# A change to a kernel

A Trainium2 kernel in raw Bass. Each change is traced through the code before it is run; then its result is given, and at the end why.

## The inputs

The reference program's inputs, by name, type and shape:

~~~text
x: float32 [3327, 256]
adj: int32 [3327, 3327]
L0_gnn_W: float32 [256, 256]
L0_gnn_r: float32 [512, 1]
L0_ffn_gate_w: float32 [256, 8]
L0_ffn_gate_b: float32 [8]
L0_ffn_W1: float32 [8, 256, 512]
L0_ffn_b1: float32 [8, 512]
L0_ffn_W2: float32 [8, 512, 256]
L0_ffn_b2: float32 [8, 256]
L1_gnn_weight: float32 [256, 256]
L1_gnn_weight_u: float32 [4, 64, 1]
L1_gnn_weight_v: float32 [4, 64, 1]
L1_gnn_bias: float32 [1, 256]
L1_gnn_proj_w: float32 [256, 256]
L1_gnn_proj_b: float32 [256]
L1_ffn_Wr: float32 [256, 8]
L1_ffn_br: float32 [8]
L1_ffn_ln_g: float32 [8, 256]
L1_ffn_ln_b: float32 [8, 256]
L1_ffn_W1: float32 [8, 256, 1024]
L1_ffn_b1: float32 [8, 1024]
L1_ffn_W2: float32 [8, 1024, 256]
L1_ffn_b2: float32 [8, 256]
~~~

## The kernel

This version passes the check below. Parts that the changes do not touch are left out, as marked.

~~~python
from contextlib import ExitStack
import concourse.bass as bass
from concourse import mybir
ALU = mybir.AluOpType
ACT = mybir.ActivationFunctionType
F32 = mybir.dt.float32
BF16 = mybir.dt.bfloat16
U8 = mybir.dt.uint8
I8 = mybir.dt.int8
U32 = mybir.dt.uint32
F8 = mybir.dt.float8e4
F8W = mybir.dt.float8e5
I32 = mybir.dt.int32
AXX = mybir.AxisListType.X
P = 128
NODES = 3327
T = 26
# ... lines 18 to 20 left out
VW = 260
# ... lines 22 to 24 left out
PAIRS = T // 2
# ... lines 26 to 29 left out
V_AT = MASK_AT + MASK_WORDS
# ... lines 31 to 35 left out
def at(start, size):
    return bass.ds(start, size)
class Layer:
    def __init__(self, heads, bins, width):
        self.H = heads
# ... lines 41 to 45 left out
        self.tail = NP - self.blocks * width
# ... lines 47 to 49 left out
def program(nc, x_in, adjT, w0T, w0, r0, w1, w1T, uv1, proj_wT, bias1, proj_b1,
# ... lines 51 to 53 left out
    with ctx:
        def sb(name, shape, dt=F32):
            return ctx.enter_context(nc.sbuf_tensor(name, shape, dt))
        def sem(name):
            held.append(nc.alloc_semaphore(name=name))
            return held[-1]
# ... lines 60 to 66 left out
        X = sb("X", [P, T * D])
        arena = sb("arena", [P, ARENA])
        def words(start, n):
            return arena[:, start:start + n]
        mask = words(MASK_AT, MASK_WORDS).bitcast(U8)
        V = words(V_AT, T * VW)
# ... lines 73 to 88 left out
        d_all = sb("d_all", [P, 4 * T])
        neg_sj = sb("neg_sj", [P, 4 * T])
        far = sb("far", [P, 1])
        is_far = sb("is_far", [P, 1], I32)
        ones = sb("ones", [P, P], BF16)
        earlier = sb("earlier", [P, P], BF16)
# ... lines 95 to 103 left out
        den = sb("den", [P, 16])
        rden = sb("rden", [P, 16])
# ... lines 106 to 117 left out
        def constants_gpsimd(pool):
# ... lines 119 to 126 left out
            pool.memset(earlier[:, :], 1.0).then_inc(tri_base, 1)
# ... lines 128 to 142 left out
        def mask_loads_gpsimd(pool, weights_loaded):
            pool.wait_ge(weights_loaded, 48)
            pool.wait_ge(x_loaded, 32)
            def load(pair, slot):
                for half in range(2):
                    c = 2 * pair + half
                    pool.dma_start(mask[:, at(c * NP, NP)].rearrange("p (a n) -> p a n", a=2),
                                   adjT[at(c * P, P), :].rearrange("p (a n) -> p a n", a=2)
                                   ).then_inc(mask_loaded[slot], 16)
            load(0, 0)
            load(1, 1)
            with pool.Fori(0, PAIRS // 2 - 1) as g:
                for slot in range(2):
                    pool.wait_ge(mask_loaded[slot], 32 * g + 32)
# ... lines 157 to 159 left out
        class Attention:
            def __init__(self, L, tag):
# ... lines 162 to 257 left out
                self.exp_ready = [sem(f"{tag}exp_ready{k}") for k in range(n_exp)]
# ... lines 259 to 284 left out
            def values_vector(self, v):
# ... lines 286 to 293 left out
                if H > 1:
                    v.memset(V.rearrange("p (c n) -> p c n", n=65)[:, :, 64:65], 1.0)
                    v.tensor_tensor(self.pbias[:, 0:D], self.pbias[:, 0:D], self.pbias[:, D:2 * D],
                                    ALU.add).then_inc(self.pb, 1)
# ... lines 298 to 301 left out
                def norm(i, s):
                    t = 2 * i + s
                    v.wait_ge(self.tp_ready[s], i + 1)
                    v.tensor_scalar(self.xn[s], X[:, at(t * D, D)], mv[:, at(t, 1)], rstd[:, at(t, 1)],
                                    ALU.subtract, ALU.mult).then_inc(self.xn_ready[s], 1)
                def keep(i, s):
# ... lines 308 to 310 left out
                    if H > 1:
                        v.tensor_copy(V[:, at(t * VW, VW)].rearrange("p (h n) -> p h n", n=65)[:, :, 0:64],
                                      vb[:, 0:D].rearrange("p (h n) -> p h n", n=64))
                        v.tensor_tensor(X[:, at(t * D, D)], X[:, at(t * D, D)], self.pbias[:, 0:D],
                                        ALU.add).then_inc(self.pb, 1)
# ... lines 316 to 393 left out
            def bins_vector(self, v):
# ... lines 395 to 403 left out
                v.scalar_tensor_tensor(out=top_add[:, 0:H], in0=bin_w[:, 0:H], scalar=0.125, in1=s_min[:, 0:H],
                                       op0=ALU.mult, op1=ALU.add).then_inc(self.bin_steps, 1)
                v.wait_ge(const_ready, CONSTS)
                for h in range(H):
                    v.tensor_scalar(edges[:, h * B:(h + 1) * B], bin_no[:, 0:B], bin_w[:, h:h + 1], s_min[:, h:h + 1],
                                    ALU.mult, ALU.add).then_inc(self.edge_ready, 1)
# ... lines 410 to 417 left out
            def far_vector(self, v):
# ... lines 419 to 421 left out
                v.tensor_tensor(edges[:, 0:H], reach_all[:, 0:H], reach_all[:, H:2 * H], ALU.add).then_inc(st, 1)
# ... lines 423 to 492 left out
            def rows_vector(self, v):
# ... lines 494 to 505 left out
                for h in range(H):
                    v.tensor_reduce(f3[:, h, :], self.cpos.rearrange("p (t h b) -> p h t b", h=H, b=B)[:, h, :, :],
                                    AXX, ALU.add).then_inc(self.found_done, 1)
                v.wait_ge(self.found_done, H)
                for h in range(H):
                    v.tensor_scalar(m_row[:, h * T:(h + 1) * T], found[:, h * T:(h + 1) * T], bin_w[:, h:h + 1],
                                    top_add[:, h:h + 1], ALU.mult, ALU.add).then_inc(self.top_done, 1)
# ... lines 513 to 515 left out
                v.tensor_tensor(m, si, m, ALU.add).then_inc(self.m_steps, 1)
# ... lines 517 to 520 left out
                v.tensor_tensor(q_cols[:, 0:HT], si, found[:, 0:HT], ALU.subtract).then_inc(self.m_steps, 1)
                v.scalar_tensor_tensor(out=q_cols[:, HT:2 * HT], in0=si, scalar=SLOPE, in1=found[:, 0:HT],
                                       op0=ALU.mult, op1=ALU.subtract).then_inc(self.m_steps, 1)
# ... lines 524 to 559 left out
            def attend_scalar(self, a):
                L, H = self.L, self.L.H
                def body(b, bp, r, nt):
                    a.wait_ge(self.rows_loaded[r], 16 * (bp + 1))
                    with a.Fori(0, PAIRS) as i:
                        for s in range(2):
                            for h in range(H):
                                a.wait_ge(self.exp_used[h], b * T + 2 * i + s + 1)
                                a.activation(self.exp_bank[h][:, 0:nt * P], self.rows[r][:, h * L.W:h * L.W + nt * P],
                                             ACT.Exp, bias=s_all[:, at(h * T + 2 * i + s, 1)]
                                             ).then_inc(self.exp_ready[h], 1)
                self.each_block(a, body)
            def attend_vector(self, v):
                L, H, W = self.L, self.L.H, self.L.W
                def body(b, bp, r, nt):
                    w = nt * P
                    rows = self.rows[r]
                    with v.Fori(0, PAIRS) as i:
                        for s in range(2):
                            c = 2 * i + s
                            v.wait_ge(self.prob_used[s], b * PAIRS + i + 1)
                            for h in range(H):
                                v.wait_ge(self.exp_ready[h], b * T + c + 1)
                                v.scalar_tensor_tensor(
                                    out=self.prob[s][:, h * W:h * W + w], in0=rows[:, (H + h) * W:(H + h) * W + w],
                                    scalar=d_all[:, at(h * T + c, 1)], in1=self.exp_bank[h][:, 0:w],
# ... lines 586 to 598 left out
                    for n in range(nt):
                        acc = bank[n][:, 0:H * (L.HD + 1)].rearrange("p (h x) -> p h x", h=H)
                        v.tensor_copy(den[:, n * H:(n + 1) * H], acc[:, :, L.HD]).then_inc(self.b_done, 1)
                    done = b * (self.nt + 2) + nt
                    v.wait_ge(self.b_done, done)
                    v.scalar_tensor_tensor(out=den[:, 0:nt * H], in0=den[:, 0:nt * H], scalar=0.0,
                                           in1=den[:, 0:nt * H], op0=ALU.is_equal, op1=ALU.add
                                           ).then_inc(self.b_done, 1)
                    v.wait_ge(self.b_done, done + 1)
                    v.reciprocal(rden[:, 0:nt * H], den[:, 0:nt * H]).then_inc(self.b_done, 1)
                    v.wait_ge(self.b_done, done + 2)
                    for n in range(nt):
                        t = b * self.nt + n
                        for h in range(H):
                            xh = X[:, at(t * D + h * 64, 64)]
                            last = v.scalar_tensor_tensor(out=xh, in0=bank[n][:, h * 65:h * 65 + 64],
                                                          scalar=rden[:, n * H + h:n * H + h + 1], in1=xh,
                                                          op0=ALU.mult, op1=ALU.add)
                    last.then_inc(self.acc_free, 1)
                    v.wait_ge(self.acc_free, b + 1 + 1)
                    v.sem_inc(self.rows_free[r], 1)
                self.each_block(v, body)
            def attend_tensor(self, pe):
                L, H, W = self.L, self.L.H, self.L.W
                cols = H * (L.HD + 1)
                def body(b, bp, r, nt):
# ... lines 625 to 627 left out
                    with pe.Fori(0, PAIRS) as i:
                        for s in range(2):
                            c = 2 * i + s
                            pe.wait_ge(self.prob_ready[s], b * PAIRS + i + 1)
                            for n in range(nt):
                                for h in range(H):
                                    hw = L.HD + 1
                                    last = pe.matmul(bank[n][:, h * hw:(h + 1) * hw],
                                                     self.prob[s][:, h * W + n * P:h * W + (n + 1) * P],
                                                     V[:, at(c * VW + h * hw, hw)],
# ... lines 638 to 640 left out
            def each_chunk(self, eng, body):
                with eng.Fori(0, T // 4) as i:
# ... lines 643 to 646 left out
            def single_scalar(self, a):
                def body(b, bp, r, nt):
                    a.wait_ge(self.rows_loaded[r], 16 * (bp + 1))
                    def chunk(c, q, i):
                        s, used = q % 2, b * PAIRS + 2 * i + q // 2
                        a.wait_ge(self.exp_used[s], used + 1)
                        a.activation(self.exp_bank[s][:, 0:nt * P], self.rows[r][:, 0:nt * P], ACT.Exp,
                                     bias=s_all[:, at(c, 1)]).then_inc(self.exp_ready[s], 1)
                    self.each_chunk(a, chunk)
                self.each_block(a, body)
            def single_vector(self, v):
                L, W, nt_ = self.L, self.L.W, self.nt
                def larger(b, r, nt, c, q, i):
                    w, s, used = nt * P, q % 2, b * PAIRS + 2 * i + q // 2
                    v.wait_ge(self.prob_used[q], b * (7 - q // 2) + i + 1)
                    v.wait_ge(self.exp_ready[s], used + 1)
                    v.scalar_tensor_tensor(out=self.prob[q][:, 0:w], in0=self.rows[r][:, W:W + w],
                                           scalar=d_all[:, at(c, 1)], in1=self.exp_bank[s][:, 0:w],
# ... lines 665 to 670 left out
                def normalise(b, bp, r, nt):
                    v.wait_ge(self.acc_done[r], bp + 1)
                    for n in range(nt):
                        last = v.reciprocal(rden[:, n:n + 1], bank[3 * r + n][:, D:D + 1])
                    last.then_inc(self.b_done, 1)
                    v.wait_ge(self.b_done, b + 1)
                    for n in range(nt):
                        last = v.tensor_scalar(self.attn_out[:, at((b * nt_ + n) * D, D)], bank[3 * r + n][:, 0:D],
                                               rden[:, n:n + 1], None, ALU.mult)
                    last.then_inc(self.banks_free[r], 1)
                def body(b, bp, r, nt, earlier_block=None):
# ... lines 682 to 685 left out
                    if earlier_block is not None:
                        normalise(*earlier_block)
                    with v.Fori(1, T // 4) as i:
# ... lines 689 to 696 left out
                    v.sem_inc(self.rows_free[r], 1)
                B = L.blocks
                body(0, 0, 0, nt_)
                with v.Fori(0, (B - 2) // 2) as j:
# ... lines 701 to 703 left out
                body(B, B // 2, 0, L.tail // P, (B - 1, B // 2 - 1, 1, nt_))
                normalise(B, B // 2, 0, L.tail // P)
            def single_tensor(self, pe):
                L = self.L
                def body(b, bp, r, nt):
# ... lines 709 to 712 left out
                    def chunk(c, q, i):
                        pe.wait_ge(self.prob_ready[q], b * (7 - q // 2) + i + 1)
                        for n in range(nt):
                            last = pe.matmul(bank[3 * r + n][:, 0:D + 1], self.prob[q][:, n * P:(n + 1) * P],
                                             V[:, at(c * VW, D + 1)], start=False, stop=False,
# ... lines 718 to 728 left out
            def gelu_vector(self, v):
                with v.Fori(0, PAIRS) as i:
                    v.wait_ge(self.out_ready, i + 1)
                    xs = X[:, at(i * 2 * D, 2 * D)]
                    v.tensor_tensor(xs, xs, self.attn_out[:, at(i * 2 * D, 2 * D)], ALU.add
                                    ).then_inc(self.x_added, 1)
            def gelu_sync(self, sp):
                with sp.Fori(0, PAIRS) as i:
                    sp.wait_ge(self.x_added, i + 1)
                    sp.dma_start(xd[at(i * 2 * P, 2 * P), :].rearrange("(t p) d -> p t d", p=P),
                                 X[:, at(i * 2 * D, 2 * D)].rearrange("p (t d) -> p t d", d=D)
                                 ).then_inc(self.x_kept, 16)
                sp.wait_ge(self.x_kept, 16 * PAIRS)
        class Signed:
            W = 512
            NT = W // P
            BLOCKS = NP // W
            STEP = 4
# ... lines 747 to 753 stand in the diff
                k = WORK_AT
                pw = T * 2 * self.KW // 2
                self.parts = [words(k + s * pw, pw).bitcast(BF16) for s in range(2)]
                k += 2 * pw
                self.row = [words(k + r * self.W, self.W) for r in range(2)]
                k += 2 * self.W
                sw = self.STEP * self.W // 4
                self.sign = [words(k + s * sw, sw) for s in range(2)]
                k += 2 * sw
                self.split = []
# ... lines 764 to 772 stand in the diff
                self.exp_sj = neg_sj
# ... lines 774 to 783 stand in the diff
                self.pos_ready = sem(tag + "pos_ready")
                self.steep_ready = sem(tag + "steep_ready")
                self.neg_ready = [sem(f"{tag}neg_ready{s}") for s in range(3)]
# ... lines 787 to 794 stand in the diff
                        body(j, r, self.NT)
                body(self.BLOCKS // 2, 0, self.NT // 2)
            def row_sync(self, sp):
                H = self.H
                flat = qd.rearrange("r p -> (r p)")
                with sp.Fori(0, H) as h:
                    def body(j, r, nt):
                        sp.wait_ge(self.row_used[r], h * (4 - r) + j + 1)
                        sp.dma_start(self.row[r][:, 0:nt * P],
# ... lines 804 to 806 left out
            def sign_scalar(self, a):
                H, W = self.H, self.W
                a.activation(d_all[:, 0:H * T], s_all[:, 0:H * T], ACT.Exp, scale=SLOPE)
                a.activation(self.exp_sj[:, 0:H * T], s_all[:, 0:H * T], ACT.Exp).then_inc(self.exp_ready, 1)
                a.wait_ge(self.row_steps, H + 3)
                a.activation(q_cols[:, 0:2 * H * T], q_cols[:, 0:2 * H * T], ACT.Exp).then_inc(self.exp_ready, 1)
                a.activation(self.steep_sj, s_all[:, 0:H * T], ACT.Copy, scale=STEEP).then_inc(self.steep_ready, 1)
                a.wait_ge(self.steep_ready, 1)
                for h in range(H):
                    def body(j, r, nt, h=h):
                        b = h * 7 + 2 * j + r
                        def step(st, chunks, slot):
                            c = 4 * st
                            if st == 0:
                                a.wait_ge(self.neg_ready[2], b + 1)
                            else:
                                a.wait_ge(self.neg_ready[slot], b * 3 + st // 2 + 1)
                            a.wait_ge(self.pos_ready, b * 7 + max(st - 1, 0) + 1)
                            a.sem_inc(self.waited["a"], 1)
                            for q in range(chunks):
                                last = a.activation(self.sign[slot].bitcast(F8W)[:, q * W:q * W + nt * P],
                                                    self.row[r][:, 0:nt * P], ACT.Sigmoid, scale=STEEP,
                                                    bias=self.steep_sj[:, h * T + c + q:h * T + c + q + 1],
                                                    saturate=False)
                            last.then_inc(self.sign_ready[slot], 1)
                        a.wait_ge(self.row_loaded[r], (h * (4 - r) + j + 1) * 16)
                        for st in range(self.STEPS):
                            step(st, 4, st % 2)
                        step(self.STEPS, 2, 0)
# ... lines 836 to 875 stand in the diff
                si, top, low = s_all[:, HT:2 * HT], m_row[:, 0:HT], found[:, 0:HT]
                for h in range(H):
                    v.tensor_scalar(top[:, h * T:(h + 1) * T], si[:, h * T:(h + 1) * T], reach_all[:, h:h + 1], None,
                                    ALU.add).then_inc(st, 1)
                v.wait_ge(st, H)
                v.scalar_tensor_tensor(out=low, in0=top, scalar=SLOPE, in1=top, op0=ALU.mult, op1=ALU.max
                                       ).then_inc(st, 1)
                v.wait_ge(st, H + 1)
                v.tensor_tensor(q_cols[:, 0:HT], si, low, ALU.subtract).then_inc(st, 1)
# ... lines 885 to 893 stand in the diff
                    w = nt * P // 4
                    def ring(t):
                        return t.bitcast(U32).rearrange("p (q w) -> p q w", w=W // 4)[:, 0:chunks, 0:w]
                    m = m32[:, at(c * NW, chunks * NW)].rearrange("p (q w) -> p q w", w=NW)[:, :, at(k * (W // 4), w)]
                    sg = ring(self.sign[sslot])
                    pos, neg = (ring(t) for t in self.split[slot])
                    v.wait_ge(self.sign_ready[sslot], sn + 1)
                    v.wait_ge(self.split_used[slot], n_slot + 1)
                    v.scalar_tensor_tensor(out=pos, in0=sg, scalar=1, in1=m, op0=ALU.logical_shift_left,
# ... lines 903 to 983 stand in the diff
                                for q in range(4 if st < self.STEPS else 2):
                                    c = st * 4 + q
                                    for n in range(nt):
                                        for kind in range(2):
                                            last = pe.matmul(
                                                bank[r * NT + n][:, kind * KW:(kind + 1) * KW],
                                                self.split[slot][kind].bitcast(F8)[:, q * W + n * P:q * W + (n + 1) * P],
                                                self.parts[p][:, (2 * c + kind) * KW:(2 * c + kind + 1) * KW],
# ... lines 992 to 999 stand in the diff
                self.HC = hidden // P
                self.HB = hidden // 512
                self.W1 = [words(weights_at + s * KC * hidden, KC * hidden) for s in range(2)]
                self.W2 = words(weights_at + E * KC * hidden, E * self.HC * D)
                b1_at = weights_at + E * KC * hidden + E * self.HC * D
                self.b1 = words(b1_at, E * self.HC)
                k = scratch_at
                TE = T * E
# ... lines 1008 to 1027 left out
                self.sums = words(k, T)
# ... lines 1029 to 1039 left out
                self.base = words(k, E)
# ... lines 1041 to 1130 left out
                start_at_one.extend(self.tp_ready + self.xt_ready + self.xn_ready + self.tx_ready + self.xgt_ready
                                    + self.h_ready + self.ht_ready + self.y_ready + self.ry_ready + self.ry_free
                                    + self.hot_used)
            def route_sync(self, sp, gate_w, gate_b, b1m, w2m, total, ln):
# ... lines 1135 to 1137 left out
                if self.second_norm:
                    sp.dma_start(self.ln_g, ln[0]).then_inc(self.lng_loaded, 16)
                    sp.dma_start(self.ln_b, ln[1]).then_inc(self.lng_loaded, 16)
                    sp.dma_start(total[0:NP, :].rearrange("(t p) d -> p t d", p=P),
                                 X[:, :].rearrange("p (t d) -> p t d", d=D)).then_inc(self.x_spilled, 16)
                def load_w2(parts):
                    n = w2m.shape[1] // 8
                    for g in parts:
# ... lines 1146 to 1160 left out
            def route_vector(self, v):
# ... lines 1162 to 1164 left out
                def step(ins):
                    n[0] += 1
                    ins.then_inc(r, 1)
                    v.wait_ge(r, n[0])
                scale = rstd[:, :]
                if self.second_norm:
# ... lines 1171 to 1173 left out
                    v.tensor_scalar(self.scale_x, self.scale_x, EPS, None, ALU.add).then_inc(self.var_ready, 1)
                    v.wait_ge(self.sd_ready, 2)
                    step(v.reciprocal(self.scale_x, self.scale_x))
                    scale = self.scale_x
# ... lines 1178 to 1182 left out
                with v.Fori(0, PAIRS) as i:
                    for s in range(2):
                        t = 2 * i + s
                        v.wait_ge(self.tp_ready[s], i + 1)
                        v.tensor_scalar(self.xn[s], X[:, at(t * D, D)], mv[:, at(t, 1)], rstd[:, at(t, 1)],
                                        ALU.subtract, ALU.mult).then_inc(self.xn_ready[s], 1)
# ... lines 1189 to 1211 left out
                v.tensor_tensor(self.e2, self.top2, self.top1, ALU.subtract).then_inc(self.picked, 1)
                v.tensor_tensor(self.routed, self.pick1, self.pick2, ALU.add).then_inc(self.picked, 1)
# ... lines 1214 to 1283 left out
            def route_scalar(self, a):
# ... lines 1285 to 1292 left out
                def scaled(i):
# ... lines 1294 to 1367 left out
            def tiles_gpsimd(self, pool, total):
# ... lines 1369 to 1374 left out
                for g in range(RUN_TILES):
# ... lines 1376 to 1379 left out
                    if g > 0:
                        pool.wait_ge(self.added, 16 * g)
                        pool.sem_inc(self.ry_free[(g - 1) % 2], 1)
                    pool.indirect_dma_start(total[:, :],
                                            bass.IndirectOffsetOnAxis(ap=slot_row[:, g:g + 1], axis=0),
                                            self.ry[g % 2], None, compute_op=ALU.add).then_inc(self.added, 16)
                pool.wait_ge(self.added, 16 * RUN_TILES)
            def tiles_tensor(self, pe):
                HID, HC = self.HID, self.HC
# ... lines 1389 to 1427 left out
            def tiles_scalar(self, a):
                HC = self.HC
# ... lines 1430 to 1472 left out
        def layer_norm_stats(v, sems, nth=1):
            with v.Fori(0, 2) as half:
# ... lines 1475 to 1477 left out
            v.wait_ge(sems.stat, T * nth)
            st = stats[:, :].rearrange("p (t k) -> p t k", k=6)
            half_sum, half_diff, m2 = mv[:, 0:T], mv[:, T:2 * T], mv[:, 2 * T:3 * T]
            v.tensor_tensor(half_sum, st[:, :, 1], st[:, :, 4], ALU.add).then_inc(sems.aggr, 1)
            v.tensor_tensor(half_diff, st[:, :, 1], st[:, :, 4], ALU.subtract).then_inc(sems.aggr, 1)
            v.tensor_tensor(m2, st[:, :, 2], st[:, :, 5], ALU.add).then_inc(sems.aggr, 1)
            v.wait_ge(sems.aggr, 6 * nth - 3)
# ... lines 1485 to 1487 left out
            v.wait_ge(sems.aggr, 6 * nth - 1)
            v.scalar_tensor_tensor(out=m2, in0=m2, scalar=1.0 / D, in1=half_diff, op0=ALU.mult, op1=ALU.add
                                   ).then_inc(sems.aggr, 1)
            v.wait_ge(sems.aggr, 6 * nth)
            v.tensor_scalar(rstd[:, :], m2, EPS, None, ALU.add).then_inc(sems.var_ready, 1)
            v.wait_ge(sems.sd_ready, nth)
            v.reciprocal(rstd[:, :], rstd[:, :]).then_inc(sems.rstd_ready, 1)
            v.wait_ge(sems.rstd_ready, nth)
        def layer_norm_sqrt(a, sems, nth=1):
            a.wait_ge(sems.var_ready, nth)
# ... lines 1498 to 1501 left out
        def give_ones(eng, sems):
            for free in sems:
                eng.sem_inc(free, 1)
        with nc.Block() as block:
            @block.sync
            def _(sp):
                loads_sync(sp)
                give_ones(sp, a0_ones[0::2])
            @block.scalar
            def _(a):
                A0.values_sync(a)
            @block.tensor
            def _(pe):
                give_ones(pe, a0_ones[1::2])
            @block.gpsimd
            def _(pool):
                constants_gpsimd(pool)
        with nc.Block() as block:
            @block.sync
            def _(sp):
                A0.rows_sync(sp)
            @block.gpsimd
            def _(pool):
                mask_loads_gpsimd(pool, A0.w_loaded)
            @block.vector
            def _(v):
                v.wait_ge(x_loaded, 32)
                A0.values_vector(v)
                A0.reach_vector(v)
                A0.bins_vector(v)
                A0.count_vector(v)
                A0.rows_vector(v)
            @block.scalar
            def _(a):
                A0.values_scalar(a)
                A0.count_scalar(a)
                A0.rows_scalar(a)
            @block.tensor
            def _(pe):
                A0.values_tensor(pe)
                A0.reach_tensor(pe)
                A0.count_tensor(pe)
                A0.rows_tensor(pe)
        X0 = Experts(512, "x0_", V_AT, 38016, False)
        x0_sems, x0_ones = hand_over()
        with nc.Block() as block:
            @block.sync
            def _(sp):
                A0.attend_sync(sp)
                give_ones(sp, x0_ones)
                for t in (xs, xd, out):
                    sp.dma_start(t[NP:NP + P, :], zeros[:, :].bitcast(F32)).then_inc(spare_clean, 16)
                A0.gelu_sync(sp)
                sp.wait_ge(spare_clean, 48)
            @block.vector
            def _(v):
                A0.single_vector(v)
                A0.gelu_vector(v)
            @block.scalar
            def _(a):
                A0.single_scalar(a)
                A0.gelu_scalar(a)
            @block.tensor
            def _(pe):
                A0.single_tensor(pe)
        nc.clear_and_free_semaphores(a0_sems)
        def experts_blocks(X_, total, next_ones, gate_w, gate_b, w1m, b1m, w2m, b2m, ln=None):
            with nc.Block() as block:
                @block.sync
                def _(sp):
                    X_.route_sync(sp, gate_w, gate_b, b1m, w2m, total, ln)
                @block.gpsimd
                def _(pool):
                    X_.route_gpsimd(pool)
                @block.vector
                def _(v):
                    X_.route_vector(v)
                @block.scalar
                def _(a):
                    X_.route_scalar(a)
                @block.tensor
                def _(pe):
                    X_.route_tensor(pe)
            with nc.Block() as block:
                @block.sync
                def _(sp):
                    give_ones(sp, next_ones)
                    X_.tiles_sync(sp, w1m, b1m, b2m)
                @block.gpsimd
                def _(pool):
                    X_.tiles_gpsimd(pool, total)
                @block.vector
                def _(v):
                    X_.tiles_vector(v)
                @block.scalar
                def _(a):
                    X_.tiles_scalar(a)
                @block.tensor
                def _(pe):
                    X_.tiles_tensor(pe)
# ... lines 1602 to 1605 left out
        with nc.Block() as block:
            @block.sync
            def _(sp):
                X0.back_sync(sp)
            @block.vector
            def _(v):
                m32 = words(MASK_AT, MASK_WORDS).bitcast(U32)
                v.tensor_scalar(m32, m32, 3, None, ALU.logical_shift_left)
        nc.clear_and_free_semaphores(x0_sems)
        nc.all_engine_barrier()
        Q1 = Signed(A1, "q1_")
        q1_sems, q1_ones = hand_over()
        with nc.Block() as block:
            @block.sync
            def _(sp):
                give_ones(sp, q1_ones)
                A1.values_sync(sp)
                A1.own_row_sync(sp)
            @block.vector
            def _(v):
                A1.values_vector(v)
                A1.reach_vector(v)
                A1.far_vector(v)
            @block.scalar
            def _(a):
                A1.values_scalar(a)
                A1.own_row_scalar(a)
            @block.tensor
            def _(pe):
                A1.values_tensor(pe)
                A1.reach_tensor(pe)
                A1.own_row_tensor(pe)
        nc.clear_and_free_semaphores(A1.before_attend)
        nc.all_engine_barrier()
        X1 = Experts(1024, "x1_", 0, 40960, True)
        x1_sems, x1_ones = hand_over()
        with nc.Block() as block:
            @block.sync
            def _(sp):
                with sp.If(sp.value_load(is_far[0:1, 0:1], min_val=0, max_val=1) > 0):
                    A1.rows_sync(sp)
                    A1.attend_sync(sp)
# ... lines 1648 to 1657 stand in the diff
                    A1.bins_vector(v)
                    A1.count_vector(v)
                    A1.rows_vector(v)
                    A1.attend_vector(v)
                with v.Else():
                    Q1.split_vector(v)
            @block.scalar
            def _(a):
                with a.If(a.value_load(is_far[0:1, 0:1], min_val=0, max_val=1) > 0):
                    A1.count_scalar(a)
                    A1.rows_scalar(a)
                    A1.attend_scalar(a)
                with a.Else():
                    Q1.sign_scalar(a)
            @block.tensor
            def _(pe):
                with pe.If(pe.value_load(is_far[0:1, 0:1], min_val=0, max_val=1) > 0):
                    A1.count_tensor(pe)
                    A1.rows_tensor(pe)
                    pe.wait_ge(A1.qt_copied, 2)
                    A1.attend_tensor(pe)
                with pe.Else():
                    Q1.products_tensor(pe)
        nc.clear_and_free_semaphores(a1_sems + q1_sems)
        experts_blocks(X1, out, [], gate1, gate_b1, m1w1, m1b1, m1w2, m1b2, (ln_g1, ln_b1))
def kernel(x, adj, L0_gnn_W, L0_gnn_r, L0_ffn_gate_w, L0_ffn_gate_b, L0_ffn_W1, L0_ffn_b1, L0_ffn_W2, L0_ffn_b2,
# ... lines 1684 to 1726 left out
    args = {k: nc.dram_tensor(k, a.shape, mybir.dt.from_np(a.dtype), kind="ExternalInput").ap()
            for k, a in arrays.items()}
    out = nc.dram_tensor("out", (NP + P, D), F32, kind="ExternalOutput").ap()
    qd = nc.dram_tensor("qd", (3 * 4 * T, P), F32, kind="Internal").ap()
    xd = nc.dram_tensor("xd", (NP + P, D), F32, kind="Internal").ap()
    xs = nc.dram_tensor("xs", (NP + P, D), F32, kind="Internal").ap()
# ... lines 1733 to 1735 left out
~~~

## The check

Each version is built for the chip and then run in the instruction-level simulator with its race detector on. The run must end, and the outputs must be finite and agree with the reference within bounds. A version can fail by a data race, a semaphore race, a deadlock, NaN or inf, wrong values, a read of memory that it has not written, or a refusal by the build. The simulator fills memory that was never written with NaN and refuses most reads of bytes that still belong to an earlier tile. The race detector takes semaphore waits and drains, with what follows from them, as order. Queue order serves between TensorE's matmuls and transposes, except in the row-tile case below; on another engine it does not order a compute instruction's write after an earlier compute instruction's read, whatever the distance. It also counts as data races, when nothing orders them, two engines on one PSUM bank and 32-partition quadrant, reads included; two matmuls from different row tiles of one tiling mode into one bank and quadrant; and two Pool instructions in which different Q7 cores both read or both write the same 16 partitions, the cores being counted from each operand's start partition. A wait on an engine's compute instruction covers its earlier compute instructions. Most reads of SBUF or PSUM bytes last written under another tensor's name are refused, padding included.

## Change 1, to the kernel above

~~~diff
--- before.py
+++ after.py
@@ -747,7 +747,6 @@
             STEPS = T // STEP
             HC = 65
             KW = 3 * HC
-            FIRST = 6
             def __init__(self, A, tag):
                 self.A, self.H = A, A.L.H
                 assert self.BLOCKS == 6 and NP - 6 * self.W == self.W // 2 and T == 4 * self.STEPS + 2
@@ -764,9 +763,9 @@
                 for size in (sw, sw, sw // 2):
                     self.split.append([words(k, size), words(k + size, size)])
                     k += 2 * size
-                tw = 2 * 2 * self.HC
-                self.scaled = [words(k + s * tw, tw) for s in range(2)]
-                k += 2 * tw
+                tw = 2 * self.STEP * self.HC
+                self.scaled = words(k, tw)
+                k += tw
                 self.sums = words(k, self.NT * 2 * self.HC)
                 k += self.NT * 2 * self.HC
                 assert k <= ARENA, k
@@ -774,10 +773,8 @@
                 self.steep_sj = m_row[:, 0:self.H * T]
                 self.exp_ready = sem(tag + "exp_ready")
                 self.row_steps = sem(tag + "row_steps")
-                self.scale_steps = [sem(tag + "scale_pool"), sem(tag + "scale_dve")]
-                self.parts_ready = [sem(f"{tag}parts_ready{s}") for s in range(2)]
-                self.first_ready = sem(tag + "first_ready")
-                self.parts_used = [sem(f"{tag}parts_used{s}") for s in range(2)]
+                self.scale_steps = sem(tag + "scale_steps")
+                self.parts_ready = sem(tag + "parts_ready")
                 self.row_loaded = [sem(f"{tag}row_loaded{r}") for r in range(2)]
                 self.row_used = [sem(f"{tag}row_used{r}") for r in range(2)]
                 self.sign_ready = [sem(f"{tag}sign_ready{s}") for s in range(2)]
@@ -787,8 +784,8 @@
                 self.split_used = [sem(f"{tag}split_used{s}") for s in range(3)]
                 self.bank_free = [sem(f"{tag}bank_free{r}") for r in range(2)]
                 self.fold_steps = sem(tag + "fold_steps")
-                self.waited = {e: sem(tag + "waited_" + e) for e in ("a", "dve", "pe", "pool")}
-                start_at_one.extend(self.row_used + [self.pos_ready] + self.neg_ready + self.split_used + self.bank_free)
+                self.waited = {e: sem(tag + "waited_" + e) for e in ("a", "dve", "pe")}
+                start_at_one.extend(self.row_used + [self.pos_ready, self.parts_ready] + self.neg_ready + self.split_used + self.bank_free)
             def each_block(self, eng, body):
                 with eng.Fori(0, self.BLOCKS // 2) as j:
                     for r in range(2):
@@ -836,40 +833,41 @@
                         a.wait_ge(self.sign_ready[0], b * 4 + 4)
                         a.sem_inc(self.row_used[r], 1)
                     self.each_block(a, body)
-            def scale(self, eng, who, h, slot, first, last, before):
-                HC, steps = self.HC, self.scale_steps[who]
-                f = self.scaled[who].rearrange("p (k c x) -> p k c x", k=2, c=2)
-                with eng.Fori(first, last) as i:
-                    done = before + (i - first) * 5
-                    vals = V[:, at(2 * i * VW, 2 * VW)].rearrange("p (c n) -> p c n", c=2)[:, :, h * HC:(h + 1) * HC]
-                    out_ = self.parts[slot][:, at(2 * i * 2 * self.KW, 4 * self.KW)].rearrange(
-                        "p (c k g x) -> p k c g x", c=2, k=2, g=3)
-                    for kind, e in enumerate((self.exp_sj, d_all)):
-                        last_ = eng.tensor_tensor(f[:, kind, :, :], vals,
-                                                  e[:, at(h * T + 2 * i, 2)].rearrange("p (c o) -> p c o", o=1)
-                                                  .to_broadcast([P, 2, HC]), ALU.mult)
-                    last_.then_inc(steps, 1)
-                    eng.wait_ge(steps, done + 1)
-                    for g in range(2):
-                        eng.tensor_copy(out_[:, :, :, g, :], f).then_inc(steps, 1)
-                        eng.wait_ge(steps, done + 2 * g + 2)
-                        if who == 0:
-                            eng.sem_inc(self.waited["pool"], 1)
-                        sub_out = f if g == 0 else out_[:, :, :, 2, :]
-                        eng.tensor_tensor(sub_out, f, out_[:, :, :, g, :], ALU.subtract).then_inc(steps, 1)
-                        eng.wait_ge(steps, done + 2 * g + 3)
-            def scale_gpsimd(self, pool):
-                n = PAIRS - self.FIRST
-                for h in range(self.H):
-                    if h == 0:
-                        pool.wait_ge(self.exp_ready, 2)
-                    if h >= 2:
-                        pool.wait_ge(self.parts_used[h % 2], h // 2)
-                    before = 0 if h == 0 else 5 * (n + (h - 1) * PAIRS)
-                    self.scale(pool, 0, h, h % 2, self.FIRST if h == 0 else 0, PAIRS, before)
-                    total = 5 * (n + h * PAIRS)
-                    pool.wait_ge(self.scale_steps[0], total)
-                    pool.sem_inc(self.parts_ready[h % 2], 1)
+            def part_views(self, h, group, chunks):
+                c0 = group * self.STEP
+                f = self.scaled.rearrange("p (k c x) -> p k c x", k=2, c=self.STEP)[:, :, 0:chunks, :]
+                out_ = self.parts[h % 2][:, at(c0 * 2 * self.KW, chunks * 2 * self.KW)].rearrange(
+                    "p (c k g x) -> p k c g x", c=chunks, k=2, g=3)
+                return c0, h * 7 + group, f, out_
+            def part_scale(self, v, h, group, chunks):
+                c0, nth, f, out_ = self.part_views(h, group, chunks)
+                vals = V[:, at(c0 * VW, chunks * VW)].rearrange("p (c n) -> p c n", c=chunks)[
+                    :, :, h * self.HC:(h + 1) * self.HC]
+                v.wait_ge(self.parts_ready, nth + 1)
+                for kind, e in enumerate((self.exp_sj, d_all)):
+                    last = v.tensor_tensor(f[:, kind, :, :], vals,
+                                           e[:, at(h * T + c0, chunks)].rearrange("p (c o) -> p c o", o=1)
+                                           .to_broadcast([P, chunks, self.HC]), ALU.mult)
+                last.then_inc(self.scale_steps, 1)
+            def part_round(self, v, h, group, chunks, g):
+                _, nth, f, out_ = self.part_views(h, group, chunks)
+                v.wait_ge(self.scale_steps, nth * 4 + 2 * g + 1)
+                v.tensor_copy(out_[:, :, :, g, :], f).then_inc(self.scale_steps, 1)
+            def part_rest(self, v, h, group, chunks):
+                _, nth, f, out_ = self.part_views(h, group, chunks)
+                v.wait_ge(self.scale_steps, nth * 4 + 2)
+                v.tensor_tensor(f, f, out_[:, :, :, 0, :], ALU.subtract).then_inc(self.scale_steps, 1)
+            def part_low(self, v, h, group, chunks):
+                _, nth, f, out_ = self.part_views(h, group, chunks)
+                v.wait_ge(self.scale_steps, nth * 4 + 4)
+                v.sem_inc(self.waited["dve"], 1)
+                v.tensor_tensor(out_[:, :, :, 2, :], f, out_[:, :, :, 1, :], ALU.subtract).then_inc(self.parts_ready, 1)
+            def scale_group(self, v, h, group, chunks):
+                self.part_scale(v, h, group, chunks)
+                self.part_round(v, h, group, chunks, 0)
+                self.part_rest(v, h, group, chunks)
+                self.part_round(v, h, group, chunks, 1)
+                self.part_low(v, h, group, chunks)
             def split_vector(self, v):
                 H, W, NT, HC = self.H, self.W, self.NT, self.HC
                 HT, st = H * T, self.row_steps
@@ -885,9 +883,7 @@
                 v.scalar_tensor_tensor(out=q_cols[:, HT:2 * HT], in0=si, scalar=SLOPE, in1=low, op0=ALU.mult,
                                        op1=ALU.subtract).then_inc(st, 1)
                 v.wait_ge(self.exp_ready, 2)
-                self.scale(v, 1, 0, 0, 0, self.FIRST, 0)
-                v.wait_ge(self.scale_steps[1], 5 * self.FIRST)
-                v.sem_inc(self.first_ready, 1)
+                self.scale_group(v, 0, 0, 4)
                 m32 = words(MASK_AT, MASK_WORDS).bitcast(U32)
                 NW = NP // 4
                 def step(b, k, c, chunks, nt, sslot, sn, slot, n_slot, nth):
@@ -903,81 +899,115 @@
                                            op1=ALU.bitwise_and).then_inc(self.pos_ready, 1)
                     v.scalar_tensor_tensor(out=neg, in0=sg, scalar=0x08080808, in1=m, op0=ALU.bitwise_xor,
                                            op1=ALU.bitwise_and).then_inc(self.neg_ready[slot], 1)
-                def add_parts(h, k, j, r, nt):
-                    base = (h * 7 + k) * 7
-                    st = self.fold_steps
-                    v.wait_ge(self.split_used[2], h * 7 + k + 2)
-                    for n in range(nt):
-                        last = v.tensor_reduce(self.sums[:, n * 2 * HC:(n + 1) * 2 * HC]
+                st_ = self.fold_steps
+                def sums4(nt):
+                    return self.sums[:, 0:nt * 2 * HC].rearrange("p (n k x) -> p n k x", n=nt, k=2)
+                def fold_sum(first, last, h, k, j, r, nt):
+                    if first == 0:
+                        v.wait_ge(self.split_used[2], h * 7 + k + 2)
+                    for n in range(first, min(last, nt)):
+                        done = v.tensor_reduce(self.sums[:, n * 2 * HC:(n + 1) * 2 * HC]
                                                .rearrange("p (k x) -> p k x", k=2),
                                                bank[r * NT + n][:, 0:6 * HC]
                                                .rearrange("p (k g x) -> p k x g", k=2, g=3), AXX, ALU.add)
-                    last.then_inc(st, 1)
-                    v.wait_ge(st, base + 1)
+                        if n == nt - 1:
+                            done.then_inc(st_, 1)
+                def fold_scale(h, k, j, r, nt):
+                    v.wait_ge(st_, (h * 7 + k) * 7 + 1)
                     v.sem_inc(self.bank_free[r], 1)
-                    s4 = self.sums[:, 0:nt * 2 * HC].rearrange("p (n k x) -> p n k x", n=nt, k=2)
                     ac = q_cols[:, 0:2 * H * T].rearrange("p (k q) -> p q k", k=2)[:, at(h * T + k * NT, nt), :]
-                    v.tensor_tensor(s4, s4, ac.rearrange("p n (k o) -> p n k o", o=1).to_broadcast([P, nt, 2, HC]),
-                                    ALU.mult).then_inc(st, 1)
-                def add_output(h, k, j, r, nt):
+                    v.tensor_tensor(sums4(nt), sums4(nt), ac.rearrange("p n (k o) -> p n k o", o=1)
+                                    .to_broadcast([P, nt, 2, HC]), ALU.mult).then_inc(st_, 1)
+                def fold_kinds(h, k, j, r, nt):
+                    s4 = sums4(nt)
+                    v.wait_ge(st_, (h * 7 + k) * 7 + 2)
+                    v.tensor_tensor(s4[:, :, 0, :], s4[:, :, 0, :], s4[:, :, 1, :], ALU.add).then_inc(st_, 1)
+                def fold_den(h, k, j, r, nt):
+                    dn = sums4(nt)[:, :, 0, HC - 1]
+                    v.wait_ge(st_, (h * 7 + k) * 7 + 3)
+                    v.scalar_tensor_tensor(out=den[:, 0:nt], in0=dn, scalar=0.0, in1=dn, op0=ALU.is_equal,
+                                           op1=ALU.add).then_inc(st_, 1)
+                def fold_inverse(h, k, j, r, nt):
+                    v.wait_ge(st_, (h * 7 + k) * 7 + 4)
+                    v.reciprocal(rden[:, 0:nt], den[:, 0:nt]).then_inc(st_, 1)
+                def fold_norm(h, k, j, r, nt):
+                    o = sums4(nt)[:, :, 0, 0:64]
+                    v.wait_ge(st_, (h * 7 + k) * 7 + 5)
+                    v.tensor_tensor(o, o, rden[:, 0:nt].rearrange("p (n o) -> p n o", o=1)
+                                    .to_broadcast([P, nt, 64]), ALU.mult).then_inc(st_, 1)
+                def fold_out(h, k, j, r, nt):
                     base = (h * 7 + k) * 7
-                    st = self.fold_steps
-                    s4 = self.sums[:, 0:nt * 2 * HC].rearrange("p (n k x) -> p n k x", n=nt, k=2)
-                    v.wait_ge(st, base + 2)
-                    v.tensor_tensor(s4[:, :, 0, :], s4[:, :, 0, :], s4[:, :, 1, :], ALU.add).then_inc(st, 1)
-                    v.wait_ge(st, base + 3)
-                    dn = s4[:, :, 0, HC - 1]
-                    v.scalar_tensor_tensor(out=den[:, 0:nt], in0=dn, scalar=0.0, in1=dn, op0=ALU.is_equal,
-                                           op1=ALU.add).then_inc(st, 1)
-                    v.wait_ge(st, base + 4)
-                    v.reciprocal(rden[:, 0:nt], den[:, 0:nt]).then_inc(st, 1)
-                    v.wait_ge(st, base + 5)
-                    o = s4[:, :, 0, 0:64]
-                    v.tensor_tensor(o, o, rden[:, 0:nt].rearrange("p (n o) -> p n o", o=1)
-                                    .to_broadcast([P, nt, 64]), ALU.mult).then_inc(st, 1)
-                    v.wait_ge(st, base + 6)
                     xh = X[:, at(k * NT * D, nt * D)].rearrange("p (n d) -> p n d", d=D)[:, :, at(h * 64, 64)]
-                    v.tensor_tensor(xh, xh, o, ALU.add).then_inc(st, 1)
-                    v.wait_ge(st, base + 7)
+                    v.wait_ge(st_, base + 6)
+                    v.tensor_tensor(xh, xh, sums4(nt)[:, :, 0, 0:64], ALU.add).then_inc(st_, 1)
+                    v.wait_ge(st_, base + 7)
                     v.sem_inc(self.waited["dve"], 1)
-                def block_(h, k, nt, earlier_block=None):
+                def fold(*block):
+                    fold_sum(0, 4, *block)
+                    for f in (fold_scale, fold_kinds, fold_den, fold_inverse, fold_norm, fold_out):
+                        f(*block)
+                def first_block():
+                    for c in range(2):
+                        step(0, 0, 4 * c, 4, NT, c, 0, c, 0, c)
+                        self.scale_group(v, 0, 1 + c, 4)
+                    for c in range(2):
+                        step(0, 0, 8 + 4 * c, 4, NT, c, 1, c, 1, 2 + c)
+                        self.scale_group(v, 0, 3 + c, 4)
+                    for c in range(2):
+                        step(0, 0, 16 + 4 * c, 4, NT, c, 2, c, 2, 4 + c)
+                        self.scale_group(v, 0, 5 + c, 4 - 2 * c)
+                    step(0, 0, T - 2, 2, NT, 0, 3, 2, 0, 6)
+                    self.scale_group(v, 1, 0, 4)
+                def block_(h, k, nt, earlier):
                     b = h * 7 + k
-                    for s in range(2):
-                        step(b, k, 4 * s, 4, nt, s, b * (4 - s), s, b * 3, b * 7 + s)
-                    if earlier_block is not None:
-                        add_parts(*earlier_block)
-                    for s in range(2):
-                        step(b, k, 8 + 4 * s, 4, nt, s, b * (4 - s) + 1, s, b * 3 + 1, b * 7 + 2 + s)
-                    if earlier_block is not None:
-                        add_output(*earlier_block)
-                    for s in range(2):
-                        step(b, k, 16 + 4 * s, 4, nt, s, b * (4 - s) + 2, s, b * 3 + 2, b * 7 + 4 + s)
+                    part = (v, h + 1, k, 4 if nt == NT else 2) if h + 1 < H else None
+                    step(b, k, 0, 4, nt, 0, b * 4, 0, b * 3, b * 7)
+                    step(b, k, 4, 4, nt, 1, b * 3, 1, b * 3, b * 7 + 1)
+                    fold_sum(0, 2, *earlier)
+                    step(b, k, 8, 4, nt, 0, b * 4 + 1, 0, b * 3 + 1, b * 7 + 2)
+                    fold_sum(2, 4, *earlier)
+                    fold_scale(*earlier)
+                    step(b, k, 12, 4, nt, 1, b * 3 + 1, 1, b * 3 + 1, b * 7 + 3)
+                    fold_kinds(*earlier)
+                    if part:
+                        self.part_scale(*part)
+                    fold_den(*earlier)
+                    step(b, k, 16, 4, nt, 0, b * 4 + 2, 0, b * 3 + 2, b * 7 + 4)
+                    fold_inverse(*earlier)
+                    if part:
+                        self.part_round(*part, 0)
+                    fold_norm(*earlier)
+                    step(b, k, 20, 4, nt, 1, b * 3 + 2, 1, b * 3 + 2, b * 7 + 5)
+                    if part:
+                        self.part_rest(*part)
+                    fold_out(*earlier)
                     step(b, k, T - 2, 2, nt, 0, b * 4 + 3, 2, b, b * 7 + 6)
-                with v.Fori(0, H // 2) as hp:
-                    for p in range(2):
-                        h = 2 * hp + p
-                        tail = (6, 3, 0, NT // 2)
-                        block_(h, 0, NT, (h - 1, *tail) if p == 1 else None)
-                        with v.Fori(0, 2) as j:
-                            block_(h, 2 * j + 1, NT, (h, 2 * j, j, 0, NT))
-                            block_(h, 2 * j + 2, NT, (h, 2 * j + 1, j, 1, NT))
-                        block_(h, 5, NT, (h, 4, 2, 0, NT))
-                        block_(h, 6, NT // 2, (h, 5, 2, 1, NT))
-                        if p == 1:
-                            add_parts(h, *tail)
-                            add_output(h, *tail)
+                    if part:
+                        self.part_round(*part, 1)
+                        self.part_low(*part)
+                for h in range(H):
+                    tail = (6, 3, 0, NT // 2)
+                    if h == 0:
+                        first_block()
+                    else:
+                        block_(h, 0, NT, (h - 1, *tail))
+                    with v.Fori(0, 2) as j:
+                        block_(h, 2 * j + 1, NT, (h, 2 * j, j, 0, NT))
+                        block_(h, 2 * j + 2, NT, (h, 2 * j + 1, j, 1, NT))
+                    block_(h, 5, NT, (h, 4, 2, 0, NT))
+                    block_(h, 6, NT // 2, (h, 5, 2, 1, NT))
+                fold(H - 1, *tail)
             def products_tensor(self, pe):
                 H, W, NT, KW = self.H, self.W, self.NT, self.KW
-                pe.wait_ge(self.first_ready, 1)
                 with pe.Fori(0, H // 2) as hp:
                     for p in range(2):
                         h = 2 * hp + p
                         def body(j, r, nt):
                             b = h * 7 + 2 * j + r
                             pe.wait_ge(self.bank_free[r], h * (4 - r) + j + 1)
-                            pe.wait_ge(self.parts_ready[p], hp + 1)
                             for st in range(self.STEPS + 1):
                                 slot, nth = (st % 2, b * 3 + st // 2) if st < self.STEPS else (2, b)
+                                pe.wait_ge(self.parts_ready, h * 7 + st + 2)
                                 pe.wait_ge(self.pos_ready, b * 7 + st + 2)
                                 pe.wait_ge(self.neg_ready[slot], nth + 2)
                                 pe.sem_inc(self.waited["pe"], 1)
@@ -992,8 +1022,6 @@
                                                 start=(c == 0 and kind == 0), stop=False, skip_group_check=True)
                                 last.then_inc(self.split_used[slot], 1)
                         self.each_block(pe, body)
-                        pe.wait_ge(self.split_used[2], h * 7 + 8)
-                        pe.sem_inc(self.parts_used[p], 1)
         class Experts:
             def __init__(self, hidden, tag, weights_at, scratch_at, second_norm):
                 self.HID, self.tag, self.second_norm = hidden, tag, second_norm
@@ -1648,10 +1676,6 @@
                 with sp.Else():
                     Q1.row_sync(sp)
                 give_ones(sp, x1_ones)
-            @block.gpsimd
-            def _(pool):
-                with pool.If(pool.value_load(is_far[0:1, 0:1], min_val=0, max_val=1) < 1):
-                    Q1.scale_gpsimd(pool)
             @block.vector
             def _(v):
                 with v.If(v.value_load(is_far[0:1, 0:1], min_val=0, max_val=1) > 0):
~~~

### Trace

1. The hunks in order.
   - `FIRST` is removed.
   - `self.scaled` becomes one buffer of `2 * STEP * HC` words.
   - `scale_steps` and `parts_ready` become single semaphores. `first_ready` and `parts_used` go.
   - The `"pool"` entry of `waited` goes, and `parts_ready` joins `start_at_one`.
   - `scale` and `scale_gpsimd` are replaced by `part_scale`, `part_round`, `part_rest`, `part_low` and `scale_group`, all on VectorE. They touch `scaled`, `parts[h % 2]`, `V`, `exp_sj` and `d_all`.
   - The prologue now scales group 0 only.
   - `add_parts`/`add_output` become seven `fold_*` pieces (`sums`, `den`, `rden`, `X`, PSUM banks, `fold_steps`, `bank_free`). `first_block` is new, `block_` interleaves differently, and the head loop is a Python loop.
   - TensorE waits `parts_ready` per step, and the waits and increments on `first_ready` and `parts_used` vanish.
   - The gpsimd function of the last attention block goes.

2. Space. Before, `scaled` was two buffers of `2*2*65 = 260` words, 520 in all. Now it is one of `2*4*65 = 520` words. `k` is unchanged after it, so `assert k <= ARENA` sees the same number.

3. Does the `scale_steps` count match its waits? Group `nth = h*7 + group` increments it four times: `part_scale`, `part_round` 0, `part_rest`, `part_round` 1. The waits are `4*nth+1`, `+2`, `+3` and `+4`. For nth = 0 these are 1, 2, 3, 4; for nth = 8 they are 33 to 36. Each instruction waits for the one that produced its operand, as VectorE needs: the Trainium skill's VectorE page says the DRAIN does not make a same-engine read-after-write safe. The next group rewrites `f` only after `v.wait_ge(self.parts_ready, nth + 1)`, which covers the previous `part_low`, the last reader of `f`. Closed.

4. Does `parts_ready` reach every TensorE wait? It starts at 1, and group nth brings it to nth + 2. TensorE waits `h * 7 + st + 2`, which is group st of head h. The last wait is 21 + 6 + 2 = 29, and the final value is 1 + 28 = 29. Group 6 has two chunks, c0 = 24, in `first_block` (`4 - 2 * c` at c = 1) and in `block_` (`4 if nt == NT else 2`). All 26 chunks are written.

5. Can a write to `parts[(h+1) % 2]` overtake TensorE's reads for head h-1? In `block_(h, 0)`, `fold_sum(0, 2, ...)` waits `split_used[2] >= (h-1)*7 + 6 + 2 = 7h + 1`, so every block of head h-1 has finished. The first write to `parts` comes later, in `part_round`. Head 1's group 0, at the end of `first_block`, goes into `parts[1]`, which had no reader. No overlap exists.

6. First block, b = 0. Step 0 and step 1 need `split_used` 1. Between them `scale_group(v, 0, 1, 4)` makes group 1, and group 2 follows step 1. Step 2 waits `split_used[0] >= 2`, meaning TensorE's st = 0. TensorE needs `bank_free[0] >= 1` (initial one), `parts_ready >= 2` (group 0 from the prologue), `pos_ready >= 2` and `neg_ready[0] >= 2`, all available. Step 3 waits for st = 1, which needs group 1, already there. Steps 4 and 5 need groups 2 and 3, also there. Step 6 uses slot 2, count 1. Then `scale_group(v, 1, 0, 4)` waits `parts_ready >= 8`, and 1 + 7 = 8. This block runs through.

7. Fold counts. `fold_sum` increments once, at `n == nt - 1`: for nt = 4 in the second piece, for nt = 2 in the first, where the second piece's `range(2, 2)` is empty. Scale, kinds, den, inverse, norm and out give 2 to 7, matching waits `base + 1` to `base + 7`. `fold_out` waits `base + 7` before the next fold overwrites `sums`, `den` or `rden`. Every block is folded once, the last by `fold(H - 1, *tail)`.

8. Where is `bank_free` now incremented relative to the steps that need TensorE's progress? The increment moved into `fold_scale`, and `block_` runs step 0, step 1, `fold_sum(0, 2)`, the step with c = 8, `fold_sum(2, 4)`, then `fold_scale`. The step with c = 8 has slot 0 and `n_slot = b*3 + 1`, so it waits `split_used[0] >= 3b + 2`. TensorE adds three to that semaphore per block (st = 0, 2, 4) from a start of 1. The wait therefore needs TensorE to finish st = 0 of this same block b.

9. A middle block, b = 1 (h = 0, k = 1). TensorE needs `bank_free[1] >= 1`, which holds at the start because banks 4 to 7 are the other half. It runs st = 0, `split_used[0]` goes from 4 to 5, and VectorE's wait for 5 passes. `fold_scale` of block 0 then raises `bank_free[0]` to 2, in time for k = 2. Consecutive blocks k = 0 to 6 alternate r, so the late increment does no harm within a head.

10. The head boundary, b = 7 (h = 1, k = 0). Block 6 of head 0 is `body(self.BLOCKS // 2, 0, ...)`, so r = 0, and head 1's block 0 also has r = 0. TensorE waits `bank_free[0] >= h*(4 - r) + j + 1 = 1*4 + 0 + 1 = 5`. Starting at 1, folds of k = 0, 2, 4 bring it to 4. The fifth comes only from `fold_scale(0, 6, 3, 0, 2)`, inside `block_(1, 0, ...)`.

11. VectorE in that block: step 0 waits `split_used[0] >= 22`, and 1 + 7*3 = 22 holds. Step 1 waits `split_used[1] >= 22`, which holds. `fold_sum(0, 2)` waits `split_used[2] >= 8`, and 1 + 7 = 8 holds. The c = 8 step then waits `split_used[0] >= 23`. Only TensorE's b = 7, st = 0 can supply it, and TensorE stands at `bank_free[0] >= 5`. `fold_scale` lies behind the waiting step on the same engine. Neither side can move.

12. Could another increment break the cycle? `bank_free` is incremented in the Signed path only by `fold_scale` and once by the ones. After its initial one, `split_used` is incremented only by TensorE in `body`, after its `bank_free` wait. The old code ran `add_parts`, with its `bank_free` increment, before the c = 8 step at odd heads, and folded the tail at the end of odd heads. Both escapes are gone.

13. Anything earlier? The fold reads banks whose matmuls `split_used[2]` has covered, and TensorE returns to them only after `bank_free`, so no bank conflict arises in head 0. The new operands are SBUF views of rank four or less on VectorE, apart from the PSUM input of `tensor_reduce`, which existed before. The path lies under `v.Else()` and depends on `is_far`, whose computation is left out. When that branch is taken, the stop is certain on every schedule.

14. Weighing. The scaling chain, its double buffering and the fold counts hold. The one fault is the circular wait at the start of head 1: VectorE on `split_used[0] >= 23`, TensorE on `bank_free[0] >= 5`. The forecast is a deadlock.

Verdict before the run: it deadlocks (chance of passing: 3 in 100).

### Result

The version deadlocked.

~~~text
DeadlockException: Deadlock detected!
simulate(): machine quiescent with 7 timeline(s) still parked — deadlock:
  Core 0: DVE waits for PE, PE waits for DVE.
  The program has branches, so an instruction said to be still to come may never run.
  Core 0: DVE is stuck at I-6316 (TensorScalarPtr, kernel.py:898): q1_split_used0 (Sem193) is 22 and must be >= 23. PE I-9702 (Matmult, kernel.py:1018) adds 1 on each pass of its loop, and PE is stuck in that loop at I-14012; 17 more instructions would add to it.
  Core 0: PE is stuck at I-14012 (FusedRegOps): q1_bank_free0 (Sem196) is 4 and must be >= 5. DVE I-6319 (EventSemaphore, just before kernel.py:919) would add 1, but comes 2 instructions after I-6316, where DVE is stuck; 9 more instructions would add to it.
  Core 0: PL is stuck at I-11149 (EventSemaphore, just before kernel.py:1705): barrier_Pool_Activation_PE_DVE_SP_gather (Sem96) is 0 and must be >= 4. ACT I-11140 (Drain, just before kernel.py:1526) would add 1, but comes 370 instructions after I-8596, where ACT is stuck; 11 more instructions would add to it.
  Core 0: ACT is stuck at I-8596 (RegisterAlu, just before kernel.py:824): q1_neg_ready0 (Sem190) is 23 and must be >= 24. DVE I-6317 (TensorScalarPtr, kernel.py:900) would add 1, but comes 1 instruction after I-6316, where DVE is stuck; 43 more instructions would add to it.
  ... the rest is left out
~~~

## Trying a fix

Step 11 found this fault: DVE parks at I-6316 with `q1_split_used0` 22 of 23, while PE parks at I-14012 with `q1_bank_free0` 4 of 5. The repair must put the tail's reads and `bank_free` increment before the c = 8 step.

~~~diff
--- before.py
+++ after.py
@@ -965,7 +965,7 @@
                     step(b, k, 4, 4, nt, 1, b * 3, 1, b * 3, b * 7 + 1)
                     fold_sum(0, 2, *earlier)
-                    step(b, k, 8, 4, nt, 0, b * 4 + 1, 0, b * 3 + 1, b * 7 + 2)
                     fold_sum(2, 4, *earlier)
                     fold_scale(*earlier)
+                    step(b, k, 8, 4, nt, 0, b * 4 + 1, 0, b * 3 + 1, b * 7 + 2)
                     step(b, k, 12, 4, nt, 1, b * 3 + 1, 1, b * 3 + 1, b * 7 + 3)
                     fold_kinds(*earlier)
~~~

At b = 7 both sum pieces need only `split_used[2] >= 8`, already reached, and `fold_scale` then lifts `bank_free[0]` to 5. TensorE runs st = 0 and supplies 23. The later heads meet the same order. No count or space changes, and the banks are still freed only after their reads complete. The remaining risk is a second fault after head 0, in the new parts chain, which the deadlock kept hidden; its waits recount correctly. Chance of passing: 88 in 100.

The patched version passed the check.

The run confirms that releasing banks before the `c = 8` step lets the simulated run end with every check met; the patched version was not run on a chip. It is a cure: `bank_free` still follows the reductions that read PSUM. It gives up part of the new interleaving, because the second sum piece and the `fold_scale` multiply no longer follow that step. The same lines serve the boundaries into heads 2 and 3, so no other place needs mending.

## Why change 1 failed

The deciding rule is in the code's semaphore counts: an engine that frees a resource must do so before it waits for work that the other engine can start only with that resource. Before the change, `add_parts` released the banks ahead of that wait at odd heads, and even heads began with the previous tail already folded. A chip would hang too, since the Trainium skill's page on debugging hangs lists unsatisfiable semaphore waits as a cause; not run.

The trace in hindsight. The forecast was right. Steps 10 and 11 decided it, and step 12 rightly found no other increment that could open the cycle.

Step 13 rested on the left-out computation of `is_far`; the result settles that doubt, because the stuck instructions belong to the `Signed` path. The recounts in steps 3, 4 and 7 hold: four `scale_steps` per group, a final `parts_ready` of 29, and seven `fold_steps` per block. The patched version passed, so no second fault showed behind the deadlock.

To carry over. When a consumer's release of PSUM banks is moved later among interleaved steps, check the block where the same bank half is used twice running, here a head's tail and the next head's first block. The release must come before any wait that needs the producer's progress in the new block.
